# A change to a kernel

A Trainium2 kernel in raw Bass. Each change is traced through the code before it is run; then its result is given, and at the end why.

## The inputs

The reference program's inputs, by name, type and shape:

~~~text
L0_attn_hidden_states: float32 [2, 512, 256]
L0_attn_in_proj_w: float32 [1024, 256]
L0_attn_conv_w: float32 [512, 4]
L0_attn_conv_b: float32 [512]
L0_attn_x_proj_w: float32 [160, 512]
L0_attn_dt_proj_w: float32 [512, 128]
L0_attn_dt_proj_b: float32 [512]
L0_attn_A_log: float32 [512, 16]
L0_attn_D: float32 [512]
L0_attn_out_proj_w: float32 [256, 512]
L0_ffn_gate_w: float32 [64, 256]
L0_ffn_w13: float32 [64, 256, 256]
L0_ffn_w2: float32 [64, 256, 128]
~~~

## The kernel

This version passes the check below. Parts that the changes do not touch are left out, as marked.

~~~python
from contextlib import ExitStack
import concourse.bass as bass
from concourse import mybir
F32 = mybir.dt.float32
BF16 = mybir.dt.bfloat16
I32 = mybir.dt.int32
U32 = mybir.dt.uint32
ALU = mybir.AluOpType
ACT = mybir.ActivationFunctionType
AX = mybir.AxisListType
P = 128
B, L, DM = 2, 512, 256
DI, NS, DC, R = 512, 16, 4, 128
E, K, INTER = 64, 8, 128
T = B * L
NT = T // P
KD = DM // P
DT = DI // P
G = B * DT
UNITS = G * NS
TILES = T * K // P + E
WGU = KD * 2 * INTER
WCOL = WGU + DM
LAG = 3
EPS = 1e-5
C = 2
CW, CB, DTB, DSKIP, ALOG, NPAR = 0, DC, DC + 1, DC + 2, DC + 3, DC + 3 + NS
assert UNITS == P and TILES == 128 and NT == G and L == 512 and DM == 2 * P and 2 * INTER == DM
def program(nc, x, w_in, par, w_x, w_dt, w_out, w_gate, w_moe, out, bc_dram, slot_x, slot_y):
    with ExitStack() as ctx:
        def sb(name, shape, dt=F32):
            return ctx.enter_context(nc.sbuf_tensor(name, shape, dt))
        def sem(name):
            return ctx.enter_context(nc.semaphore(name))
        x_sb = sb("x_sb", [P, NT, DM])
        xT = sb("xT", [P, KD, T])
        win = sb("win", [P, KD, 2 * DI])
        xpad = sb("xpad", [P, B, DT, L + DC - 1])
        u = sb("u", [P, B, DT, L])
# ... lines 40 to 45 left out
        key = sb("key", [P, NT, E])
        dA = sb("dA", [P, 2, L])
        dbu = sb("dbu", [P, 2, L])
        hc = sb("hc", [P, 2, L])
        wx = sb("wx", [P, DT, R + 3 * 2 * NS])
        parts = sb("parts", [3 * 2 * NS, L], BF16)
        pick = sb("pick", [3 * 2 * NS, 2 * NS], BF16)
        wdt = sb("wdt", [P, DI])
        wout = sb("wout", [P, DT, DM])
        wgate = sb("wgate", [P, KD, E])
        ident = sb("ident", [P, P])
        ones = sb("ones", [P, P])
# ... lines 58 to 63 left out
        d_col = sb("d_col", [P, G, 1])
        dtb2 = sb("dtb2", [P, DT, 1])
        stats = sb("stats", [P, NT, 6])
        mv = sb("mv", [P, NT, 2])
# ... lines 68 to 73 left out
        m8 = sb("m8", [P, NT, K])
        k8 = sb("k8", [P, NT, K])
        c8 = sb("c8", [P, NT, K])
        slot = sb("slot", [P, NT * K], U32)
        slot_r = sb("slot_r", [P, NT * K], U32)
        n_tile = sb("n_tile", [E, 1])
        n_junk = sb("n_junk", [E, 8])
        base = sb("base", [E, 1])
        upto = sb("upto", [E, 1])
        tile_e = sb("tile_e", [1, TILES], I32)
        xg = sb("xg", [P, 2, 2, DM])
        th = sb("th", [P, 2, INTER])
        gt = sb("gt", [P, INTER])
        hp = sb("hp", [P, L])
        PS = [ctx.enter_context(nc.psum_tensor(f"bank{i}", [P, 512], F32)) for i in range(8)]
        zeros = bc[:, 0:2].rearrange("p a b l -> p (a b l)")
        wflat = wring[0:E].rearrange("p a b -> p (a b)")
        cum, cmp = wflat[:, 0:T], wflat[:, T:T + TILES]
        bcs = dbu
        dtr = hc
        xpad_f = xpad[:].rearrange("p b d l -> p (b d l)")[:, 0:G * L].rearrange("p (g l) -> p g l", g=G)
        sp_e = xpad_f
        z_sb = xpad_f
        sp_l = dtu
        hh = wdt[:].rearrange("p (a i) -> p a i", a=4)
        c8_junk = mask
        rest = hp
        xTs = x_sb[:, 0:2]
        ysb = x_sb[:, 2:6].rearrange("p (a b) d -> p a b d", a=2)
        w_all = wring[:].rearrange("p a b -> p (a b)")
        diag = w_all[:, 0:2 * K * P].rearrange("p (k q) -> p k q", k=2 * K)
        whole = [w_all[:, i * L:(i + 1) * L] for i in range(6)]
        hc_first = whole + [hc[:, 0], hc[:, 1]]
        hc_end = [hc[:, 0], hc[:, 1], xg[:, 0].rearrange("p j d -> p (j d)"), xg[:, 1].rearrange("p j d -> p (j d)")] + [
            f[:].rearrange("p t e -> p (t e)") for f in (prob, mask, key)] + [whole[4]]
        u_g = u[:].rearrange("p b d l -> p (b d) l")
        rows = [xT[:].rearrange("p k t -> p (k t)").rearrange("p (k d) -> p k d", k=K),
                win[:].rearrange("p k e -> p (k e)").rearrange("p (k d) -> p k d", k=K),
                dt_sb[:, 0:DT].rearrange("p g l -> p (g l)").rearrange("p (k d) -> p k d", k=K),
                dtu[:, 0:DT].rearrange("p g l -> p (g l)").rearrange("p (k d) -> p k d", k=K)]
        free = [xT[:].rearrange("p k t -> p (k t)"), win[:].rearrange("p k e -> p (k e)")]
        w_buf = [f[:, i * WCOL:(i + 1) * WCOL] for f in free for i in range(2)] + [wring[:, i] for i in range(4)]
        x_buf = [xg[:, 0], xg[:, 1]] + [f[:, 2 * WCOL:2 * WCOL + 2 * DM].rearrange("p (j d) -> p j d", j=2) for f in free]
        Y_ACC, ROW, H, XT, GU, YT = PS[0], [PS[1], PS[2]], PS[3], PS[4], [PS[5], PS[6]], PS[7]
        OUT = [PS[i][:, 0:DM] for i in (4, 5, 6, 7, 1, 2, 4, 5)]
        ld_x, ld_x1, ld_gate, ld_in, ld_par, ld_wx, ld_wdt, ld_wout = map(
            sem, "ld_x ld_x1 ld_gate ld_in ld_par ld_wx ld_wdt ld_wout".split())
        consts, zset = sem("consts"), sem("zset")
        zeroed = sem("zeroed")
        ln, sd_ready = sem("ln"), sem("sd_ready")
        xt_ps, xt_ready = sem("xt_ps"), sem("xt_ready")
        pe_r, rt, ac_r = sem("pe_r"), sem("rt"), sem("ac_r")
        in_ps, in_ready, in_tap = sem("in_ps"), sem("in_ready"), sem("in_tap")
        conv = [sem(f"conv{d}") for d in range(DT)]
        u_ready = sem("u_ready")
        bc_ps, bc_row, bc_st = map(sem, "bc_ps bc_row bc_st".split())
        bc_ld = [sem(f"bc_ld{q}") for q in range(NS // 4)]
        split, picked = sem("split"), sem("picked")
        row_ps = [sem("row_ps0"), sem("row_ps1")]
        row_ok = [sem("row_ok0"), sem("row_ok1")]
        dr_ps, dr_ready = sem("dr_ps"), sem("dr_ready")
        dt_ps, dt_abs, dt_max = sem("dt_ps"), sem("dt_abs"), sem("dt_max")
        sp_x, sp_s, sp_c, sp_ln, sp_v, a_exp, small = map(sem, "sp_x sp_s sp_c sp_ln sp_v a_exp small".split())
        scat, ld_res = sem("scat"), sem("ld_res")
        dA_ok, dbu_ok, dbv_ok, scan_ok, hc_ok, hp_ok, acc_ok, y_out, yz_ok = map(
            sem, "dA_ok dbu_ok dbv_ok scan_ok hc_ok hp_ok acc_ok y_out yz_ok".split())
        xg_ld = [sem(f"xg_ld{i}") for i in range(4)]
        w_ld = [sem(f"w_ld{i}") for i in range(8)]
        y_st = [sem("y_st0"), sem("y_st1")]
        t_ok, xc_ok, gu_ok, th_ok, gt_ok, hh_ok, ye_ok, yc_ok = map(
            sem, "t_ok xc_ok gu_ok th_ok gt_ok hh_ok ye_ok yc_ok".split())
        tick = sem("tick")
        g_ld = [sem(f"g_ld{i}") for i in range(4)]
        z_ps, z_ok, c8_ok = map(sem, "z_ps z_ok c8_ok".split())
        dg_ok, cb_ok, cb_out, o_ps, fin, o_st = map(sem, "dg_ok cb_ok cb_out o_ps fin o_st".split())
        x_t = x.rearrange("(t p) d -> p t d", p=P)
        out_t = out.rearrange("(t p) d -> p t d", p=P)
        slot_x_t = slot_x.rearrange("(i j p) d -> i p j d", j=2, p=P)
        slot_y_t = slot_y.rearrange("(i j p) d -> i p j d", j=2, p=P)
        bc_v = bc_dram.rearrange("(c n) l -> c n l", c=2)
        CONSTS = 6
        RT_SUB, RT_PROB, RT_MAX, RT_REP, RT_MASK = 2, 5, 5 + NT, 5 + 2 * NT, 6 + 2 * NT
        RT_CUM0, RT_CUM, RT_NT, RT_BASE, RT_UPTO, RT_POS, RT_CMP, RT_KEY = range(RT_MASK + 1, RT_MASK + 9)
        RT_K8 = RT_KEY + NT
        RT_SLOT, RT_SLOT1, RT_TILE = RT_K8 + 1, RT_K8 + 2, RT_K8 + 3
        SP_STEPS = 3
        G1, GH, G2, G3 = 1, DT - 1, G - 2, G - 1
        QG = NS // 2
        RING, PART = 8, 4
        LIGHT = 3 * QG
        V_HEAVY, V_LAST = (GH - G1) * LIGHT, (GH - G1) * LIGHT + 4 * QG
        assert V_LAST + (G2 - GH - 1) * LIGHT == TILES
        ZERO_DMAS = 16
        Z_BANK = [PS[i] for i in (4, 5, 6, 7, 1, 2, 4, 5)]
        Z_AFTER = (4, 5, 6, 7, 8, 9, 13, 14)
        PROJ = {9: (4, 0), 11: (4, 1), 13: (5, 0), 15: (5, 1), 17: (6, 0), 19: (6, 1), 21: (7, 0), 23: (7, 1),
                25: (6, 2), 27: (7, 2), 29: (4, 2), 30: (5, 2)}
        block = ctx.enter_context(nc.Block())
        def at(t, i):
            return t[:, bass.ds(i, 1)].rearrange("p a l -> p (a l)")
        @block.sync
        def _(sp):
            sp.dma_start(x_sb[:, 0:NT // 2], x_t[:, 0:NT // 2]).then_inc(ld_x, 16)
            sp.dma_start(x_sb[:, NT // 2:NT], x_t[:, NT // 2:NT]).then_inc(ld_x1, 16)
            sp.dma_start(wgate[:], w_gate.rearrange("(k p) e -> p k e", p=P)).then_inc(ld_gate, 16)
            sp.dma_start(win[:], w_in.rearrange("(k p) e -> p k e", p=P)).then_inc(ld_in, 16)
            sp.dma_start(pars[:], par.rearrange("(t p) n -> p t n", p=P)).then_inc(ld_par, 16)
            sp.wait_ge(zset, 1)
            n = TILES * P // ZERO_DMAS
            for i in range(ZERO_DMAS):
                sp.dma_start(slot_x[i * n:(i + 1) * n].rearrange("(p r) d -> p (r d)", p=P), zeros).then_inc(zeroed, 16)
                if i == 0:
                    sp.dma_start(wx[:], w_x.rearrange("(t p) n -> p t n", p=P)).then_inc(ld_wx, 16)
                    sp.dma_start(wdt[:], w_dt).then_inc(ld_wdt, 16)
            sp.dma_start(wout[:], w_out.rearrange("(t p) n -> p t n", p=P)).then_inc(ld_wout, 16)
            sp.wait_ge(bc_row, 1)
            sp.dma_start(bc_dram, bcs[0:2 * NS, 0]).then_inc(bc_st, 16)
            sp.wait_ge(bc_st, 16)
# ... lines 192 to 200 left out
            def load_w(v, j, wait=True):
                e = sp.value_load(tile_e[0:1, bass.ds(v, 1)], min_val=0, max_val=E - 1)
                if wait:
                    sp.wait_ge(ye_ok, v - 8 + LAG + 1 + C)
                sp.dma_start(w_buf[j], w_moe[bass.ds(e, 1)].rearrange("a p n -> p (a n)")).then_inc(w_ld[j], 16)
            def load_x(i, j):
                sp.dma_start(x_buf[j], slot_x_t[bass.ds(i, 1)].rearrange("a p j d -> p (a j) d")).then_inc(xg_ld[j], 16)
            def store_y(i, j):
                sp.dma_start(slot_y_t[bass.ds(i, 1)].rearrange("a p j d -> p (a j) d"), ysb[:, j]).then_inc(y_st[j], 16)
            sp.wait_ge(z_ps, G)
            for i in range(4):
                load_w(i, i, False)
# ... lines 213 to 217 left out
            def octet(O, last=False):
                for i in range(8):
                    if not last or i < 2:
                        load_w(8 * O + 5 + i, (5 + i) % 8)
                    if i % 2 and not last:
                        sp.wait_ge(t_ok, 8 * O + i + 1)
                        load_x(4 * O + 4 + i // 2, i // 2)
                    if i % 2:
                        sp.wait_ge(yc_ok, 8 * O + i + 1 + C)
                        store_y(4 * O + i // 2, i // 2 % 2)
# ... lines 228 to 244 left out
        def _(pool):
# ... lines 246 to 260 left out
            for t in range(NT):
                for k in range(K):
                    pool.indirect_dma_start(
                        slot_x, bass.IndirectOffsetOnAxis(ap=slot[:, t * K + k:t * K + k + 1], axis=0),
                        x_sb[:, t, :], None).then_inc(scat, 16)
            def spread_u(g, n, j):
                pool.wait_ge(scan_ok, g * NS + n + C - 1)
                pool.sem_inc(tick, 1)
                nc.gpsimd.tensor_tensor(dbu[:, j], at(dtu, g), bc[:, bass.ds(n, 1), 0].rearrange(
                    "p a l -> p (a l)"), ALU.mult).then_inc(dbu_ok, 1)
            def add_pair(r):
                pool.wait_ge(hc_ok, G1 * NS + 2 * r + 2 + C)
                pool.wait_ge(acc_ok, G1 * NS + 2 * r + C)
                nc.gpsimd.tensor_tensor(hp[:], hc[:, 0], hc[:, 1], ALU.add).then_inc(hp_ok, 1)
            def pair(g, q):
                for j in range(2):
                    spread_u(g, 2 * q + j, j)
                add_pair((g - G1) * QG + q - 1)
# ... lines 279 to 287 left out
            pool.wait_ge(y_st[1], 16 * (TILES // 4) + 16)
            pool.wait_ge(z_ps, G)
            pool.wait_ge(dA_ok, DT * NS)
            pool.wait_ge(dbu_ok, (DT - 1) * NS)
            pool.wait_ge(dbv_ok, NS)
            for t in range(NT):
                if t >= 4:
                    pool.wait_ge(cb_ok, K * (t - 2))
                for k in range(K):
                    pool.indirect_dma_start(
                        rows[t % 4][:, k, :], None, slot_y,
                        bass.IndirectOffsetOnAxis(ap=slot_r[:, t * K + k:t * K + k + 1], axis=0)).then_inc(g_ld[t % 4], 16)
        @block.vector
        def _(dve):
            def conv_block(d):
                dve.wait_ge(in_ready, 2 * d + 2)
                dve.wait_ge(in_tap, 2 * d + 2)
                for j in range(DC - 1):
                    if j:
                        dve.wait_ge(conv[d], j)
                    nc.vector.scalar_tensor_tensor(u[:, :, d], xpad[:, :, d, j:j + L], pars[:, d, CW + j:CW + j + 1],
                                                   u[:, :, d], ALU.mult, ALU.add).then_inc(conv[d], 1)
            for t in range(NT):
                if t % (NT // 2) == 0:
# ... lines 312 to 316 left out
            dve.wait_ge(ln, 2 * NT)
            nc.vector.tensor_scalar(ve[:], mv[:, :, 1], EPS, None, ALU.add).then_inc(ln, 1)
            dve.wait_ge(sd_ready, 1)
            nc.vector.reciprocal(rstd[:], sd[:]).then_inc(ln, 1)
            dve.wait_ge(ln, 2 * NT + 2)
            for t in range(NT):
                nc.vector.tensor_scalar(x_sb[:, t], x_sb[:, t], mv[:, t, 0:1], rstd[:, t:t + 1],
                                        ALU.subtract, ALU.mult).then_inc(ln, 1)
            for h in range(2):
                dve.wait_ge(xt_ps, 2 * h + 1)
                nc.vector.tensor_copy(xT[:, 0, h * 512:(h + 1) * 512], PS[2 * h][:]).then_inc(xt_ready, 1)
            logit = PS[4][:].rearrange("p (t e) -> p t e", t=NT)
            dve.wait_ge(pe_r, 1)
            nc.vector.tensor_reduce(mx[:], logit, AX.X, ALU.max).then_inc(rt, 1)
            dve.wait_ge(rt, 1)
            nc.vector.tensor_tensor(prob[:], logit, mx[:].unsqueeze(2).broadcast_to([P, NT, E]), ALU.subtract).then_inc(rt, 1)
            dve.wait_ge(ac_r, 1)
            nc.vector.tensor_reduce(sm[:], prob[:], AX.X, ALU.add).then_inc(rt, 1)
            dve.wait_ge(rt, 3)
            nc.vector.reciprocal(rs[:], sm[:]).then_inc(rt, 1)
# ... lines 337 to 344 left out
            dve.wait_ge(rt, RT_REP)
            nc.vector.tensor_scalar(mask[:], mask[:], 0.0, None, ALU.is_lt).then_inc(rt, 1)
            dve.wait_ge(ld_par, 16)
            dve.wait_ge(consts, CONSTS)
# ... lines 349 to 351 left out
            zrow = zeros[0:E, 0:512]
            nc.vector.tensor_tensor_scan(cum[:, 0:512], zrow, PS[5][0:E, :], 0.0, ALU.add, ALU.add).then_inc(rt, 1)
            dve.wait_ge(rt, RT_CUM0)
            nc.vector.tensor_tensor_scan(cum[:, 512:1024], zrow, PS[6][0:E, :], cum[:, 511:512], ALU.add, ALU.add).then_inc(rt, 1)
            dve.wait_ge(rt, RT_CUM)
            nc.vector.tensor_scalar(n_junk[:], thr[:], cum[:, T - 1:T], None, ALU.is_lt, ALU.add,
                                    accum_out=n_tile[:]).then_inc(rt, 1)
            dve.wait_ge(pe_r, 3)
            nc.vector.tensor_scalar(base[:], PS[4][0:E, 0:1], float(P), None, ALU.mult).then_inc(rt, 1)
            dve.wait_ge(rt, RT_NT)
            nc.vector.tensor_tensor(upto[:], PS[4][0:E, 0:1], n_tile[:], ALU.add).then_inc(rt, 1)
            dve.wait_ge(rt, RT_BASE)
            nc.vector.tensor_scalar(cum, cum, base[:], None, ALU.add).then_inc(rt, 1)
            dve.wait_ge(rt, RT_UPTO)
            nc.vector.tensor_scalar(cmp, tau[:], upto[:], None, ALU.is_ge).then_inc(rt, 1)
            dve.wait_ge(pe_r, 4)
            nc.vector.tensor_tensor(key[:].rearrange("p t e -> p (t e)"), mask[:].rearrange("p t e -> p (t e)"),
# ... lines 369 to 373 left out
            k8f = k8[:].rearrange("p t k -> p (t k)")
            nc.vector.tensor_scalar(slot[:], k8f, -1.0, None, ALU.add).then_inc(rt, 1)
            nc.vector.tensor_scalar(slot_r[:], k8f, float(LAG * P - 1), None, ALU.add).then_inc(rt, 1)
            dve.wait_ge(pe_r, 5)
            nc.vector.tensor_scalar(tile_e[:], PS[4][0:1, P:P + TILES], float(E - 1), None, ALU.min).then_inc(rt, 1)
            for d in range(1, DT):
                conv_block(d)
            nc.vector.tensor_tensor(pick[:], ident[0:3 * 2 * NS, 0:2 * NS], ident[0:3 * 2 * NS, 2 * NS:2 * 2 * NS], ALU.add).then_inc(picked, 1)
            dve.wait_ge(a_exp, 1)
            for b in range(B):
                nc.vector.tensor_scalar(a_neg[:, b * DT:(b + 1) * DT], a_pos[:], -1.0, None, ALU.mult).then_inc(small, 1)
                nc.vector.tensor_copy(d_col[:, b * DT:(b + 1) * DT], pars[:, :, DSKIP:DSKIP + 1]).then_inc(small, 1)
            nc.vector.tensor_scalar(dtb2[:], pars[:, :, DTB:DTB + 1], 2.0, None, ALU.mult).then_inc(small, 1)
            dve.wait_ge(small, 5)
            dve.wait_ge(picked, 1)
            nc.vector.tensor_tensor(pick[:], pick[:], ident[0:3 * 2 * NS, 2 * 2 * NS:3 * 2 * NS], ALU.add).then_inc(picked, 1)
            dve.wait_ge(split, 1)
            nc.vector.tensor_tensor(rest[0:3 * 2 * NS], PS[3][0:3 * 2 * NS, :], parts[:], ALU.subtract).then_inc(split, 1)
            dve.wait_ge(split, 2)
            for i in range(1, 3):
                lo = slice(i * 2 * NS, (i + 1) * 2 * NS)
                nc.vector.tensor_copy(parts[lo], rest[lo]).then_inc(split, 1)
            dve.wait_ge(split, 4)
            nc.vector.tensor_tensor(parts[lo], rest[lo], parts[lo], ALU.subtract).then_inc(split, 1)
            def over_zero(g):
                dve.wait_ge(dt_abs, g + 1)
                nc.vector.tensor_scalar(dt_sb[:, g], PS[4 + g % 4][:], dtb2[:, g % DT], 0.0, ALU.add, ALU.max).then_inc(dt_max, 1)
            def rounded(g):
                dve.wait_ge(sp_s, g + 1)
                nc.vector.scalar_tensor_tensor(sp_e[:, g], sp_l[:, g], -1.0, sp_e[:, g], ALU.add, ALU.subtract).then_inc(sp_c, 1)
            def softplus(g):
                dve.wait_ge(sp_ln, g + 1)
                nc.vector.tensor_tensor(sp_l[:, g], sp_l[:, g], sp_e[:, g], ALU.subtract).then_inc(sp_v, 1)
                dve.wait_ge(sp_v, SP_STEPS * g + 1)
                nc.vector.tensor_tensor(dt_sb[:, g], dt_sb[:, g], sp_l[:, g], ALU.add).then_inc(sp_v, 1)
                dve.wait_ge(sp_v, SP_STEPS * g + 2)
                nc.vector.tensor_tensor(dtu[:, g], dt_sb[:, g], u_g[:, g], ALU.mult).then_inc(sp_v, 1)
            for g in range(G):
                over_zero(g)
                if g:
                    rounded(g - 1)
            rounded(G - 1)
            dve.wait_ge(dt_max, G)
            for g in range(G):
                softplus(g)
            dve.wait_ge(sp_v, SP_STEPS * G)
            for s_ in (scan_ok, hc_ok, hh_ok):
                dve.sem_inc(s_, C)
            dve.sem_inc(y_out, 1)
            def spread_u(g, n, j):
                dve.wait_ge(scan_ok, g * NS + n + C - 1)
                nc.vector.tensor_tensor(dbu[:, j], at(dtu, g), bc[:, bass.ds(n, 1), 0].rearrange("p a l -> p (a l)"),
                                        ALU.mult).then_inc(dbv_ok, 1)
            def scan(g, n, j):
                s = g * NS + n
                dve.wait_ge(dA_ok, s + 1)
                dve.wait_ge(hc_ok, s + C)
                nc.vector.tensor_tensor_scan(H[:], dA[:, j], dbu[:, j], 0.0, ALU.mult, ALU.add).then_inc(scan_ok, 1)
            def times_c(g, n, j, ring=None):
                s = g * NS + n
                dve.wait_ge(scan_ok, s + C + 1)
                nc.vector.tensor_tensor(ring[n % RING] if ring else hc[:, j], H[:], bc[:, bass.ds(n, 1), 1].rearrange("p a l -> p (a l)"),
                                        ALU.mult).then_inc(hc_ok, 1)
            def finish_group(g):
                dve.wait_ge(acc_ok, (g + 1) * NS + C)
                nc.vector.scalar_tensor_tensor(at(u_g, g), at(u_g, g), at(d_col, g), Y_ACC[:], ALU.mult, ALU.add).then_inc(y_out, 1)
                dve.wait_ge(y_out, g + 2)
                nc.vector.tensor_tensor(at(u_g, g), at(u_g, g), at(z_sb, g), ALU.mult).then_inc(yz_ok, 1)
            def hidden(v, j4):
                j, w = (j4 + 1) % 2, (j4 + 3) % 4
                dve.wait_ge(th_ok, v + 1)
                dve.wait_ge(hh_ok, v + C)
                nc.vector.scalar_tensor_tensor(gt[:], th[:, j], 1.0, GU[j][:, 0:INTER], ALU.add, ALU.mult).then_inc(gt_ok, 1)
                dve.wait_ge(ye_ok, v - 1 + C)
                dve.wait_ge(gt_ok, v + 1)
                nc.vector.scalar_tensor_tensor(hh[:, w], gt[:], 0.5, GU[j][:, INTER:2 * INTER],
                                               ALU.mult, ALU.mult).then_inc(hh_ok, 1)
            def pair0(g, q, count, ring, after=None):
                for j in range(2):
                    n = 2 * q + j
                    if n % PART == 0 and (n >= RING or g == G3):
                        dve.wait_ge(acc_ok, g * NS + n - RING + PART + C)
                    dve.wait_ge(dbv_ok, count + n + 1)
                    scan(g, n, j)
                    if j == 0 or after is None:
                        spread_u(g, n + 1, 1 - j)
                    elif len(after):
                        spread_u(after[0], 0, 0)
                    times_c(g, n, j, ring)
# ... lines 463 to 486 left out
            def light(g, v, weights):
                for c in range(4):
                    unit(g, c, 0, [(v + 3 * c, 3 * c % 4), (v + 3 * c + 1, (3 * c + 1) % 4)], weights[0])
                    unit(g, c, 1, [(v + 3 * c + 2, (3 * c + 2) % 4)], weights[1])
                    if c == 0:
                        finish_group(g - 1)
                for c in range(4, QG):
                    unit(g, c, 0, [(v + 3 * c, 3 * c % 4), (v + 3 * c + 1, (3 * c + 1) % 4)], weights[0])
                    unit(g, c, 1, [(v + 3 * c + 2, (3 * c + 2) % 4)], weights[1])
            def row_c(m):
                dve.wait_ge(row_ps[1], m + 1)
                dve.wait_ge(hc_ok, (DT - 1) * NS + m + 1 + C)
                nc.vector.tensor_copy(bc[:, bass.ds(m, 1), 1].rearrange("p a l -> p (a l)"), ROW[1][:]).then_inc(row_ok[1], 1)
            def heavy(q, rows):
                v = V_HEAVY + 4 * q
                for j in range(2):
                    unit(GH, q, j, [(v + 2 * j, 2 * j), (v + 2 * j + 1, 2 * j + 1)], (4 + 2 * j, 5 + 2 * j))
                    if rows:
                        row_c(2 * q + j - 2)
            dve.wait_ge(z_ok, G)
            with dve.Fori(G1, GH) as g:
                light(g, (g - G1) * LIGHT, [((g - G1) * 2,), ((g - G1) * 2 + 1,)])
# ... lines 509 to 535 left out
            for k in range(K):
                if k:
                    dve.wait_ge(fin, k)
                nc.vector.scalar_tensor_tensor(x_sb[:, t], rows[t % 4][:, k], c8[:, t, k:k + 1], x_sb[:, t],
                                               ALU.mult, ALU.add).then_inc(fin, 1)
            dve.wait_ge(fin, K)
            dve.wait_ge(o_ps, 4)
            nc.vector.tensor_tensor(x_sb[:, t], x_sb[:, t], OUT[t], ALU.add).then_inc(fin, 1)
        @block.scalar
        def _(act):
            act.wait_ge(ln, 2 * NT + 1)
            nc.scalar.activation(sd[:], ve[:], ACT.Sqrt).then_inc(sd_ready, 1)
            for h in range(2):
                act.wait_ge(xt_ps, 2 * h + 2)
                nc.scalar.copy(xT[:, 1, h * 512:(h + 1) * 512], PS[2 * h + 1][:]).then_inc(xt_ready, 1)
            act.wait_ge(ld_par, 16)
            nc.scalar.activation(a_pos[:], pars[:, :, ALOG:ALOG + NS], ACT.Exp).then_inc(a_exp, 1)
            act.wait_ge(rt, RT_SUB)
            nc.scalar.activation(prob[:], prob[:], ACT.Exp).then_inc(ac_r, 1)
            act.wait_ge(consts, CONSTS)
            for i in range(G):
                d, b = i // B, i % B
                act.wait_ge(in_ps, i + 1)
                nc.scalar.copy(xpad[:, b, d, DC - 1:], PS[i % 4][:]).then_inc(in_ready, 1)
                nc.scalar.activation(u[:, b, d], PS[i % 4][:], ACT.Copy, scale=pars[:, d, CW + DC - 1:CW + DC]).then_inc(in_tap, 1)
            for d in range(DT):
                act.wait_ge(conv[d], DC - 1)
                nc.scalar.activation(u[:, :, d], u[:, :, d], ACT.Silu, bias=pars[:, d, CB:CB + 1]).then_inc(u_ready, 1)
            for b in range(B):
                act.wait_ge(bc_ps, b + 1)
                if b == 0:
                    nc.scalar.copy(bcs[0:2 * NS, b], PS[2][0:2 * NS, :]).then_inc(bc_row, 1)
                else:
                    nc.scalar.copy(parts[:], PS[3][0:3 * 2 * NS, :]).then_inc(split, 1)
            for b in range(B):
                act.wait_ge(dr_ps, b + 1)
                nc.scalar.copy(dtr[:, b], PS[b][:]).then_inc(dr_ready, 1)
            act.wait_ge(small, 5)
            for g in range(G):
                act.wait_ge(dt_ps, g + 1)
                nc.scalar.activation(sp_e[:, g], PS[4 + g % 4][:], ACT.Abs, bias=dtb2[:, g % DT]).then_inc(dt_abs, 1)
                act.wait_ge(dt_abs, g + 1)
                nc.scalar.activation(sp_e[:, g], sp_e[:, g], ACT.Exp, scale=-1.0).then_inc(sp_x, 1)
                act.wait_ge(sp_x, g + 1)
                nc.scalar.activation(sp_l[:, g], sp_e[:, g], ACT.Copy, bias=1.0).then_inc(sp_s, 1)
            for g in range(G):
                act.wait_ge(sp_c, g + 1)
                nc.scalar.activation(sp_l[:, g], sp_l[:, g], ACT.Ln).then_inc(sp_ln, 1)
            act.wait_ge(sp_v, SP_STEPS * G)
            for s_ in (xc_ok, yc_ok):
                act.sem_inc(s_, C)
            def decay(g, n, j):
                act.wait_ge(scan_ok, g * NS + n + C - 1)
                act.sem_inc(tick, 1)
                nc.scalar.activation(dA[:, j], at(dt_sb, g), ACT.Exp, scale=a_neg[:, bass.ds(g, 1), bass.ds(n, 1)].rearrange(
                    "p a l -> p (a l)")).then_inc(dA_ok, 1)
            def keep_z(g):
                act.wait_ge(z_ps, g + 1)
                nc.scalar.copy(z_sb[:, g], Z_BANK[g][:]).then_inc(z_ok, 1)
            for n in range(NS):
                decay(0, n, n % 2)
                if n in Z_AFTER:
                    keep_z(Z_AFTER.index(n))
            def copies(v, Q, j4):
                j, i = j4 % 2, j4 // 2
                act.wait_ge(ye_ok, v + C + 1)
                if j == 0:
                    act.wait_ge(y_st[i], Q * 16 + 16)
                nc.scalar.copy(ysb[:, i, j], YT[:, 0:DM]).then_inc(yc_ok, 1)
                act.wait_ge(t_ok, v + 1)
                act.wait_ge(gu_ok, v + C)
                nc.scalar.copy(xTs[:, j], XT[:, 0:DM]).then_inc(xc_ok, 1)
            def tanh(v, j):
                act.wait_ge(gu_ok, v + C + 1)
                act.wait_ge(hh_ok, v + C - 1)
                nc.scalar.activation(th[:, 1 - j], GU[1 - j][:, 0:INTER], ACT.Tanh, scale=0.5).then_inc(th_ok, 1)
            def row_b(m):
                act.wait_ge(row_ps[0], m + 1)
                act.wait_ge(dbu_ok, (DT - 1 - G1) * NS + m + 1)
                act.sem_inc(tick, 1)
                nc.scalar.copy(bc[:, bass.ds(m, 1), 0].rearrange("p a l -> p (a l)"), ROW[0][:]).then_inc(row_ok[0], 1)
            def light(g, Q):
                for m in range(LIGHT):
                    R, n = Q + m // 4, m // 3 * 2 + m % 3
                    copies(4 * R + m % 4, R, m % 4)
                    if m % 3 != 0:
                        decay(g + n // NS, n % NS, n % 2)
                    tanh(4 * R + m % 4, m % 2)
            def heavy(q, rows, after=None):
                for j4 in range(4):
                    copies(V_HEAVY + 4 * q + j4, V_HEAVY // 4 + q, j4)
                    if j4 == 1:
                        decay(GH, 2 * q + 1, 1)
                    elif j4 == 3:
                        decay(*(after or (GH, 2 * q + 2)), 0)
                    tanh(V_HEAVY + 4 * q + j4, j4 % 2)
                    if rows and j4 % 2:
                        row_b(2 * q + j4 // 2 - 2)
# ... lines 634 to 646 left out
            for j in range(2):
                act.wait_ge(ye_ok, TILES + j + C + 1)
                if j == 0:
                    act.wait_ge(y_st[0], (TILES // 4) * 16 + 16)
                nc.scalar.copy(ysb[:, 0, j], YT[:, 0:DM]).then_inc(yc_ok, 1)
            act.wait_ge(c8_ok, NT * K)
            act.wait_ge(ye_ok, TILES + 2 + C)
# ... lines 654 to 656 left out
            def output(t):
                nc.scalar.copy(x_sb[:, t], OUT[t]).then_inc(cb_out, 1)
            for t in range(NT - 1):
                for i in range(4):
# ... lines 661 to 666 left out
                    for k in (2 * i, 2 * i + 1):
                        if t:
                            act.wait_ge(cb_ok, (t - 1) * K + k + 1)
                        nc.scalar.activation(diag[:, t % 2 * K + k], ident[:], ACT.Copy, scale=c8[:, t, k:k + 1]).then_inc(dg_ok, 1)
            for t in range(4, NT - 1):
                act.wait_ge(o_ps, t - 3)
                output(t)
        @block.tensor
        def _(pe):
            pe.wait_ge(consts, CONSTS)
            for h in range(2):
                pe.wait_ge(ln, 2 * NT + 2 + (h + 1) * NT // 2)
                for k in range(KD):
                    for t in range(NT // 2):
                        mm = nc.tensor.transpose(PS[2 * h + k][:, t * P:(t + 1) * P],
                                                 x_sb[:, h * NT // 2 + t, k * P:(k + 1) * P], ident[:])
                    mm.then_inc(xt_ps, 1)
            pe.wait_ge(xt_ready, 4)
            pe.wait_ge(ld_gate, 16)
            for t in range(NT):
                for k in range(KD):
                    mm = nc.tensor.matmul(PS[4][:, t * E:(t + 1) * E], xT[:, k, t * P:(t + 1) * P], wgate[:, k],
                                          start=(k == 0), stop=(k == KD - 1))
            mm.then_inc(pe_r, 1)
            pe.wait_ge(ld_in, 16)
            def project_in(i):
                d, b = i // B, i % B
                if i >= 4:
                    pe.wait_ge(in_tap, i - 3)
                for k in range(KD):
                    mm = nc.tensor.matmul(PS[i % 4][:], win[:, k, d * P:(d + 1) * P], xT[:, k, b * L:(b + 1) * L],
                                          start=(k == 0), stop=(k == KD - 1))
                mm.then_inc(in_ps, 1)
            for i in range(4):
                project_in(i)
            pe.wait_ge(rt, RT_MASK)
            for t in range(NT):
                mm = nc.tensor.transpose(PS[5 + t // 4][0:E, t % 4 * P:(t % 4 + 1) * P], mask[:, t], ident[:])
            mm.then_inc(pe_r, 1)
            project_in(4)
            pe.wait_ge(rt, RT_NT)
            nc.tensor.matmul(PS[4][0:E, 0:1], tri[:], n_tile[:], start=True, stop=True).then_inc(pe_r, 1)
            project_in(5)
            pe.wait_ge(rt, RT_POS)
            for t in range(NT):
                mm = nc.tensor.transpose(PS[7][:, t * E:(t + 1) * E], cum[:, t * P:(t + 1) * P], ident[0:E, 0:E])
            mm.then_inc(pe_r, 1)
            pe.wait_ge(rt, RT_CMP)
            nc.tensor.matmul(PS[4][0:1, P:P + TILES], ones[0:E, 0:1], cmp, start=True, stop=True).then_inc(pe_r, 1)
            project_in(6)
            project_in(7)
            pe.wait_ge(ld_wx, 16)
            pe.wait_ge(in_tap, G)
            for k in range(DT):
                pe.wait_ge(u_ready, k + 1)
                for b in range(B):
                    mm = nc.tensor.matmul(PS[2 + b][0:3 * 2 * NS], wx[:, k, R:], u[:, b, k], start=(k == 0), stop=(k == DT - 1))
                    if k == DT - 1:
                        mm.then_inc(bc_ps, 1)
                for b in range(B):
                    mm = nc.tensor.matmul(PS[b][:], wx[:, k, 0:R], u[:, b, k], start=(k == 0), stop=(k == DT - 1))
                    if k == DT - 1:
                        mm.then_inc(dr_ps, 1)
            pe.wait_ge(ld_wdt, 16)
            pe.wait_ge(rt, RT_TILE)
            for g in range(G):
                pe.wait_ge(dr_ready, g // DT + 1)
                if g >= 4:
                    pe.wait_ge(dt_max, g - 3)
                nc.tensor.matmul(PS[4 + g % 4][:], wdt[:, g % DT * P:(g % DT + 1) * P], dtr[:, g // DT],
                                 start=True, stop=True).then_inc(dt_ps, 1)
            pe.wait_ge(dt_max, G)
            def project_z(i):
                d, b = i % DT, i // DT
                for k in range(KD):
                    mm = nc.tensor.matmul(Z_BANK[i][:], win[:, k, DI + d * P:DI + (d + 1) * P], xT[:, k, b * L:(b + 1) * L],
                                          start=(k == 0), stop=(k == KD - 1))
                mm.then_inc(z_ps, 1)
            for i in range(6):
                project_z(i)
            for s_ in (gu_ok, acc_ok, ye_ok):
                pe.sem_inc(s_, C)
            pe.sem_inc(cb_ok, K)
            for c in range(2):
                pe.sem_inc(row_ok[c], 1)
            def sum_states(g, n, ring, count):
                pe.wait_ge(hc_ok, g * NS + n + C + 1)
                if n == 0:
                    pe.wait_ge(y_out, g + 1)
                mm = nc.tensor.matmul(Y_ACC[:], ident[:], ring[n % RING], start=(n == 0), stop=True, skip_group_check=True)
                if count:
                    mm.then_inc(acc_ok, count)
            for n in range(NS - 2):
                sum_states(0, n, hc_first, PART if n % PART == PART - 1 else 2 if n == NS - 3 else 0)
                if n == 6:
                    pe.wait_ge(z_ok, 2)
                    project_z(6)
                    project_z(7)
            pe.wait_ge(z_ok, G)
            def tile_slot(O, i):
                v, j = 8 * O + i, i % 2
                down(v, (i + 5) % 8)
                if j == 0:
                    pe.wait_ge(xg_ld[i // 2], O * 16 + 16)
                pe.wait_ge(xc_ok, v + C)
                for k in range(KD):
                    mm = nc.tensor.transpose(XT[:, k * P:(k + 1) * P], x_buf[i // 2][:, j, k * P:(k + 1) * P], ident[:])
                mm.then_inc(t_ok, 1)
                w = (i + 7) % 8
                pe.wait_ge(w_ld[w], O * 16 + 16)
                pe.wait_ge(hh_ok, v + C - 1)
                for half in range(2):
                    for k in range(KD):
                        mm = nc.tensor.matmul(GU[1 - j][:, half * P:(half + 1) * P],
                                              w_buf[w][:, k * 2 * P + half * P:k * 2 * P + (half + 1) * P],
                                              xTs[:, 1 - j, k * P:(k + 1) * P], start=(k == 0), stop=(k == KD - 1))
                mm.then_inc(gu_ok, 1)
            def down(v, w):
                pe.wait_ge(hh_ok, v - 1 + C)
                pe.wait_ge(yc_ok, v + C)
                nc.tensor.matmul(YT[:, 0:DM], hh[:, w % 4], w_buf[w][:, WGU:], start=True, stop=True).then_inc(ye_ok, 1)
            def sum_pair(r, g=None):
                pe.wait_ge(hp_ok, r + 2)
                if g is not None:
                    pe.wait_ge(y_out, g + 1)
                nc.tensor.matmul(Y_ACC[:], ident[:], hp[:], start=(g is not None), stop=True,
                                 skip_group_check=True).then_inc(acc_ok, 2)
            def row(c, m):
                pe.wait_ge(row_ok[c], m + 1)
                nc.tensor.matmul(ROW[c][:], pick[:, bass.ds(c * NS + m, 1)].broadcast_to([3 * 2 * NS, P]), parts[:],
                                 start=True, stop=True).then_inc(row_ps[c], 1)
            def light(g, O):
                for m in range(LIGHT):
                    tile_slot(O + m // 8, m % 8)
                    if m % 3 == 2:
                        sum_pair((g - G1) * QG + m // 3 - 1, g if m // 3 == 1 else None)
            def heavy(o, begin):
                for i in range(8):
                    q = 2 * o + i // 4
                    tile_slot(V_HEAVY // 8 + o, i)
                    if i % 4 == 2:
                        sum_pair((GH - G1) * QG + q - 1, GH if begin and i > 4 else None)
                    if i > 3 or not begin:
                        row(i % 2, 2 * q + i % 4 // 2 - 2)
# ... lines 811 to 824 left out
            def combine(t, ks):
                if ks[0] == 0:
                    nc.tensor.matmul(OUT[t], ident[:], x_sb[:, t], start=False, stop=False)
                    pe.wait_ge(g_ld[t % 4], (t // 4 + 1) * 16 * K)
                for k in ks:
                    pe.wait_ge(dg_ok, t * K + k + 1)
                    nc.tensor.matmul(OUT[t], diag[:, t % 2 * K + k], rows[t % 4][:, k], start=False,
                                     stop=(k == K - 1 and t < 4)).then_inc(cb_ok, 1)
            def project_out(t, k):
                b, c = t // (L // P), t % (L // P)
                return nc.tensor.matmul(OUT[t], u[:, b, k, c * P:(c + 1) * P], wout[:, k], start=(k == 0),
                                        stop=(k == DT - 1 and t >= 4))
            pe.wait_ge(ld_wout, 16)
# ... lines 838 to 863 left out
def kernel(**inputs):
# ... lines 865 to 868 left out
    x = a["L0_attn_hidden_states"].reshape(T, DM)
    par = np.concatenate([a["L0_attn_conv_w"], a["L0_attn_conv_b"][:, None], a["L0_attn_dt_proj_b"][:, None],
                          a["L0_attn_D"][:, None], a["L0_attn_A_log"]], axis=1)
    w_x = a["L0_attn_x_proj_w"].T
# ... lines 873 to 882 left out
    args = [nc.dram_tensor(k, v.shape, F32, kind="ExternalInput").ap() for k, v in arrays.items()]
    out = nc.dram_tensor("out", (T, DM), F32, kind="ExternalOutput").ap()
    bc_dram = nc.dram_tensor("bc_dram", (2 * NS, L), F32).ap()
    slot_x = nc.dram_tensor("slot_x", (TILES * P, DM), F32).ap()
    slot_y = nc.dram_tensor("slot_y", ((TILES + 2) * P, DM), F32).ap()
# ... lines 888 to 891 left out
~~~

## The check

Each version is built for the chip and then run in the instruction-level simulator with its race detector on. The run must end, and the outputs must be finite and agree with the reference within bounds. A version can fail by a data race, a semaphore race, a deadlock, NaN or inf, wrong values, a read of memory that it has not written, or a refusal by the build. The simulator fills memory that was never written with NaN and refuses most reads of bytes that still belong to an earlier tile.

## Change 1, to the kernel above

~~~diff
--- before.py
+++ after.py
@@ -92,7 +92,6 @@
         bcs = dbu
         dtr = hc
         xpad_f = xpad[:].rearrange("p b d l -> p (b d l)")[:, 0:G * L].rearrange("p (g l) -> p g l", g=G)
-        sp_e = xpad_f
         z_sb = xpad_f
         sp_l = dtu
         hh = wdt[:].rearrange("p (a i) -> p a i", a=4)
@@ -103,6 +102,7 @@
         w_all = wring[:].rearrange("p a b -> p (a b)")
         diag = w_all[:, 0:2 * K * P].rearrange("p (k q) -> p k q", k=2 * K)
         whole = [w_all[:, i * L:(i + 1) * L] for i in range(6)]
+        sp_e = [dA[:, 0], dA[:, 1]] + whole
         hc_first = whole + [hc[:, 0], hc[:, 1]]
         hc_end = [hc[:, 0], hc[:, 1], xg[:, 0].rearrange("p j d -> p (j d)"), xg[:, 1].rearrange("p j d -> p (j d)")] + [
             f[:].rearrange("p t e -> p (t e)") for f in (prob, mask, key)] + [whole[4]]
@@ -164,8 +164,6 @@
         V_HEAVY, V_LAST = (GH - G1) * LIGHT, (GH - G1) * LIGHT + 4 * QG
         assert V_LAST + (G2 - GH - 1) * LIGHT == TILES
         ZERO_DMAS = 16
-        Z_BANK = [PS[i] for i in (4, 5, 6, 7, 1, 2, 4, 5)]
-        Z_AFTER = (4, 5, 6, 7, 8, 9, 13, 14)
         PROJ = {9: (4, 0), 11: (4, 1), 13: (5, 0), 15: (5, 1), 17: (6, 0), 19: (6, 1), 21: (7, 0), 23: (7, 1),
                 25: (6, 2), 27: (7, 2), 29: (4, 2), 30: (5, 2)}
         block = ctx.enter_context(nc.Block())
@@ -398,12 +396,15 @@
             def over_zero(g):
                 dve.wait_ge(dt_abs, g + 1)
                 nc.vector.tensor_scalar(dt_sb[:, g], PS[4 + g % 4][:], dtb2[:, g % DT], 0.0, ALU.add, ALU.max).then_inc(dt_max, 1)
+            def plus_one(g):
+                dve.wait_ge(sp_x, g + 1)
+                nc.vector.tensor_scalar(sp_l[:, g], sp_e[g], 1.0, None, ALU.add).then_inc(sp_s, 1)
             def rounded(g):
                 dve.wait_ge(sp_s, g + 1)
-                nc.vector.scalar_tensor_tensor(sp_e[:, g], sp_l[:, g], -1.0, sp_e[:, g], ALU.add, ALU.subtract).then_inc(sp_c, 1)
+                nc.vector.scalar_tensor_tensor(sp_e[g], sp_l[:, g], -1.0, sp_e[g], ALU.add, ALU.subtract).then_inc(sp_c, 1)
             def softplus(g):
                 dve.wait_ge(sp_ln, g + 1)
-                nc.vector.tensor_tensor(sp_l[:, g], sp_l[:, g], sp_e[:, g], ALU.subtract).then_inc(sp_v, 1)
+                nc.vector.tensor_tensor(sp_l[:, g], sp_l[:, g], sp_e[g], ALU.subtract).then_inc(sp_v, 1)
                 dve.wait_ge(sp_v, SP_STEPS * g + 1)
                 nc.vector.tensor_tensor(dt_sb[:, g], dt_sb[:, g], sp_l[:, g], ALU.add).then_inc(sp_v, 1)
                 dve.wait_ge(sp_v, SP_STEPS * g + 2)
@@ -411,7 +412,11 @@
             for g in range(G):
                 over_zero(g)
                 if g:
-                    rounded(g - 1)
+                    plus_one(g - 1)
+                if g > 1:
+                    rounded(g - 2)
+            plus_one(G - 1)
+            rounded(G - 2)
             rounded(G - 1)
             dve.wait_ge(dt_max, G)
             for g in range(G):
@@ -570,18 +575,21 @@
             for b in range(B):
                 act.wait_ge(dr_ps, b + 1)
                 nc.scalar.copy(dtr[:, b], PS[b][:]).then_inc(dr_ready, 1)
+            def keep_z(g):
+                act.wait_ge(z_ps, g + 1)
+                nc.scalar.copy(z_sb[:, g], PS[g % 4][:]).then_inc(z_ok, 1)
             act.wait_ge(small, 5)
             for g in range(G):
                 act.wait_ge(dt_ps, g + 1)
-                nc.scalar.activation(sp_e[:, g], PS[4 + g % 4][:], ACT.Abs, bias=dtb2[:, g % DT]).then_inc(dt_abs, 1)
+                nc.scalar.activation(sp_e[g], PS[4 + g % 4][:], ACT.Abs, bias=dtb2[:, g % DT]).then_inc(dt_abs, 1)
                 act.wait_ge(dt_abs, g + 1)
-                nc.scalar.activation(sp_e[:, g], sp_e[:, g], ACT.Exp, scale=-1.0).then_inc(sp_x, 1)
-                act.wait_ge(sp_x, g + 1)
-                nc.scalar.activation(sp_l[:, g], sp_e[:, g], ACT.Copy, bias=1.0).then_inc(sp_s, 1)
+                nc.scalar.activation(sp_e[g], sp_e[g], ACT.Exp, scale=-1.0).then_inc(sp_x, 1)
+                if g >= 4:
+                    keep_z(g - 4)
             for g in range(G):
                 act.wait_ge(sp_c, g + 1)
                 nc.scalar.activation(sp_l[:, g], sp_l[:, g], ACT.Ln).then_inc(sp_ln, 1)
-            act.wait_ge(sp_v, SP_STEPS * G)
+            act.wait_ge(sp_v, SP_STEPS * 2)
             for s_ in (xc_ok, yc_ok):
                 act.sem_inc(s_, C)
             def decay(g, n, j):
@@ -589,13 +597,10 @@
                 act.sem_inc(tick, 1)
                 nc.scalar.activation(dA[:, j], at(dt_sb, g), ACT.Exp, scale=a_neg[:, bass.ds(g, 1), bass.ds(n, 1)].rearrange(
                     "p a l -> p (a l)")).then_inc(dA_ok, 1)
-            def keep_z(g):
-                act.wait_ge(z_ps, g + 1)
-                nc.scalar.copy(z_sb[:, g], Z_BANK[g][:]).then_inc(z_ok, 1)
             for n in range(NS):
                 decay(0, n, n % 2)
-                if n in Z_AFTER:
-                    keep_z(Z_AFTER.index(n))
+                if 2 <= n < 6:
+                    keep_z(n + 2)
             def copies(v, Q, j4):
                 j, i = j4 % 2, j4 // 2
                 act.wait_ge(ye_ok, v + C + 1)
@@ -729,21 +734,35 @@
                         mm.then_inc(dr_ps, 1)
             pe.wait_ge(ld_wdt, 16)
             pe.wait_ge(rt, RT_TILE)
-            for g in range(G):
+            def project_dt(g):
                 pe.wait_ge(dr_ready, g // DT + 1)
                 if g >= 4:
                     pe.wait_ge(dt_max, g - 3)
                 nc.tensor.matmul(PS[4 + g % 4][:], wdt[:, g % DT * P:(g % DT + 1) * P], dtr[:, g // DT],
                                  start=True, stop=True).then_inc(dt_ps, 1)
+            def project_z(g):
+                d, b = g % DT, g // DT
+                if g == 2:
+                    pe.wait_ge(bc_row, 1)
+                if g == 3:
+                    pe.wait_ge(split, 2)
+                if g >= 4:
+                    pe.wait_ge(z_ok, g - 3)
+                for k in range(KD):
+                    mm = nc.tensor.matmul(PS[g % 4][:], win[:, k, DI + d * P:DI + (d + 1) * P], xT[:, k, b * L:(b + 1) * L],
+                                          start=(k == 0), stop=(k == KD - 1))
+                if g < 4:
+                    mm.then_inc(z_ps, 1)
+                if g == G - 1:
+                    mm.then_inc(z_ps, 4)
+            for g in range(4):
+                project_dt(g)
+            for g in range(4):
+                project_z(g)
+                project_dt(4 + g)
+            for g in range(4, G):
+                project_z(g)
             pe.wait_ge(dt_max, G)
-            def project_z(i):
-                d, b = i % DT, i // DT
-                for k in range(KD):
-                    mm = nc.tensor.matmul(Z_BANK[i][:], win[:, k, DI + d * P:DI + (d + 1) * P], xT[:, k, b * L:(b + 1) * L],
-                                          start=(k == 0), stop=(k == KD - 1))
-                mm.then_inc(z_ps, 1)
-            for i in range(6):
-                project_z(i)
             for s_ in (gu_ok, acc_ok, ye_ok):
                 pe.sem_inc(s_, C)
             pe.sem_inc(cb_ok, K)
@@ -758,10 +777,6 @@
                     mm.then_inc(acc_ok, count)
             for n in range(NS - 2):
                 sum_states(0, n, hc_first, PART if n % PART == PART - 1 else 2 if n == NS - 3 else 0)
-                if n == 6:
-                    pe.wait_ge(z_ok, 2)
-                    project_z(6)
-                    project_z(7)
             pe.wait_ge(z_ok, G)
             def tile_slot(O, i):
                 v, j = 8 * O + i, i % 2
~~~

### Trace

1. Hunks in order.
 - `sp_e` stops being a view of `xpad_f`. It becomes a list: `dA[:, 0]`, `dA[:, 1]`, then `whole[0..5]` of `wring`.
 - `Z_BANK` and `Z_AFTER` go.
 - DVE gains `plus_one(g)`, writing `sp_l[:, g]` and counting `sp_s`. `rounded` and `softplus` index the list, and the loop runs with a lag of 2.
 - ACT: `keep_z` now reads `PS[g % 4]`, with calls for 0..3 inside the dt loop. The Copy with bias 1.0 is removed.
 - ACT: the final wait drops from `SP_STEPS * G` (24) to 6. `keep_z(4..7)` follows `decay(0, 2..5)`.
 - PE: `project_dt` and `project_z` are interleaved, z in banks 0..3, with new waits on `bc_row`, `split` and `z_ok`. `z_ps` is raised 1,1,1,1 and then 4.
 - PE: the `project_z(6)`/`project_z(7)` block inside the `sum_states` loop, with its `pe.wait_ge(z_ok, 2)`, is removed.

2. Who held the bytes of `sp_e` before? `wflat` puts `cum` at columns 0..1023 and `cmp` at 1024..1151 of `wring`, and `whole[0..2]` overlaps them. PE reads both before `pe_r` 5. The first dt matmul follows PE's `pe.wait_ge(rt, RT_TILE)`, and `tile_e` waits `pe_r` 5. ACT's Abs for g waits `dt_ps`, so the old readers are done. No printed line uses `dA` before the softplus. The next writers are `decay(0, 0)` and `decay(0, 1)` into `dA`, and `times_c` into `hc_first`. `decay(0, 0)` waits `scan_ok >= 1`, and `scan_ok` is first raised by DVE's `dve.sem_inc(s_, C)` after `dve.wait_ge(sp_v, SP_STEPS * G)`. That line orders both reuses.

3. Does lowering ACT's wait to 6 release anything early? It gates `xc_ok` and `yc_ok`, and the decays behind them. PE's first `down` also waits `hh_ok >= v - 1 + C`, at least 1 for v = 0, and `hh_ok` is raised by DVE after `sp_v` 24. The Exp in decay still waits on `scan_ok`. Nothing escapes here.

4. DVE softplus order. g=0: `over_zero(0)`. g=1: `over_zero(1)`, `plus_one(0)` with `sp_x >= 1`. g=2: `over_zero(2)`, `plus_one(1)`, `rounded(0)` with `sp_s >= 1`. The tail is `plus_one(7)`, `rounded(6)`, `rounded(7)` with `sp_s >= 8`. `sp_s` and `sp_c` each reach 8. Ln g waits `sp_c >= g + 1`. The same-engine write then read of `sp_l` is covered by the `sp_s` wait. The formula is unchanged: add 1, subtract 1 minus e, then the correction. All operands are fp32 in SBUF, 512 columns, which is legal.

5. Does `keep_z` into `z_sb` (still `xpad_f`) meet a reader of `xpad`? The readers are the DVE taps. ACT waited `conv[d] >= 3` for every d before its Silu, earlier on the same queue. `sp_e` no longer lives there, so `keep_z(0)` during the softplus is clean.

6. First four z banks.
 - `project_z(0)` writes PS[0]. `project_dt(0)` already waited `dr_ready >= 1`, so dtr[:, 0] has been copied out.
 - `project_dt(4)` waits `dr_ready >= 2` before `project_z(1)` writes PS[1].
 - `project_z(2)` waits `bc_row`, the only read of PS[2].
 - `project_z(3)` waits `split >= 2`. ACT supplies 1, and the DVE subtract from PS[3], itself behind `split >= 1`, supplies 2. Both readers are done.
 - The sharing is sound, and each count can be met in only one way.

7. Deadlock in the interleave? `project_dt(4)` needs `dt_max >= 1`, which needs `dt_abs` 1, which needs `dt_ps` 1; that is earlier. ACT at g=4 waits `dt_ps >= 5`, issued after z0, then runs `keep_z(0)` with `z_ps >= 1`. At g=7 it needs `dt_ps` 8 and `z_ps` 4, both issued in the order z3, dt7. `project_z(4)` waits `z_ok >= 1` and `project_z(7)` waits `z_ok >= 4`. All are met. `z_ps` ends at 4 + 4 = 8, so the SP and Pool waits on `G` pass.

8. Now the second four. `project_z(4)` leaves z4 in PS[0], z5 in PS[1], z6 in PS[2] and z7 in PS[3]. The readers are `keep_z(4)` after `decay(0, 2)`, and so on to `keep_z(7)` after `decay(0, 5)`. PS[0] is `Y_ACC` and PS[3] is `H`. The old `Z_BANK` named neither. Who writes them while z4 and z7 wait?

9. PS[3]. `scan(0, 0)` executes `nc.vector.tensor_tensor_scan(H[:], dA[:, j], dbu[:, j], ...)`. Its printed waits are `dA_ok >= 1`, `hc_ok >= 2` and, from `pair0`, `dbv_ok`. None names `z_ok` or `z_ps`. DVE's `dve.wait_ge(z_ok, G)` stands just before the `Fori` for group G1. The calls for group 0 are not printed, so could an unseen wait protect H? `decay(0, 5)` waits `scan_ok >= 0 + 5 + C - 1 = 6`. With the starting 2, that means scans 0 to 3 have completed. `keep_z(7)` stands behind it on ACT's strict FIFO queue. So four scans into PS[3] must precede the read of z7. A DVE wait for `z_ok` 8 before the first scan could only hang, so no such line can rescue this.

10. Are those accesses ordered at all? PE's `project_z(7)` write of PS[3] waits only `z_ok >= 4`. ACT passes on to `decay(0, 0)` without any wait on `z_ps` above 4. DVE reaches `scan(0, 0)` through `dA_ok`, which carries no knowledge of z7. So the PE write and the DVE write of PS[3] have no edge. Next, `keep_z(7)` against `scan(0, 4)`: the latter needs `dA_ok >= 5` and `hc_ok >= 6`, and `decay(0, 5)` does not wait for it (that would take `scan_ok` 7). ACT's read of PS[3] and DVE's scans and `times_c` reads of H therefore run side by side. The Trainium skill's PSUM page says that two engines on one bank and quadrant at once raise a collision, even read against read.

11. PS[0] likewise. `sum_states(0, 0)` waits `hc_ok >= C + 1 = 3` and `y_out >= 1`, then writes `Y_ACC` with start. `hc_ok` 3 comes from `times_c(0, 0)`. `keep_z(4)` comes after `decay(0, 2)`, which waits `scan_ok >= 3`, the completion of `scan(0, 0)`. Neither orders the PE write after ACT's read. PE's `pe.wait_ge(z_ok, G)` stands after the 14 `sum_states` calls, too late. A second unordered pair results.

12. PS[1] and PS[2] become `ROW` banks only in the later `row` calls, after PE's `z_ok` wait. Those two close.

13. Weighing. The handshakes, the buffer moves and banks 0..3 for the first four z tiles hold. The fault is z7 and z4 parked in `H` and `Y_ACC` while group 0 starts to scan and sum. z7 would also be overwritten before it is copied, giving wrong gates, but the unordered bank accesses exist on every schedule and come earlier. A race report on PSUM bank 3, or on bank 0, is the expected first failure; wrong values rank second.

Verdict before the run: it fails with a data race (chance of passing: 3 in 100).

### Result

The version failed with a data race.

~~~text
PsumBankConflict: PSUM bank conflict (core 0): DVE WRITE(bank3) and the earlier PE WRITE(bank3) both use PSUM bank 3, partitions 0-31, and nothing orders them: the earlier instruction is PE instruction #106 and engine DVE is only synchronized with PE instructions through #98.
Prior Instruction I-4648 :  PE Matmult out=[dt.float32@bank3_set:[[512, 128], [1, 512]]] in=[dt.float32@xT_set+1536:[[2048, 128], [1, 512]], dt.float32@win_set+1920:[[2048, 128], [1, 128]]] start_tensor_calc=False stop_tensor_calc=True tile_size=(128, 128) tile_position=(0, 0)  update:S[z_ps]+=4
Current Instruction I-1282 : DVE TensorScalarPtr wait:S[hc_ok]>=2 out=[dt.float32@bank3_set:[[512, 128], [1, 512]]] in=[dt.float32@dA_set:[[1024, 128], [1, 512]], 0, dt.float32@dbu_set:[[1024, 128], [1, 512]]] op0=AluOpType.mult reverse0=False op1=AluOpType.add reverse1=False apply_transpose=False is_tensor_scalar_addr=False is_scalar_tensor_tensor=True is_tensor_tensor_scan=True negate_second_output=False  update:S[scan_ok]++1
~~~

## Trying a fix

Step 10 found this fault: PE #106, with `z_ps` += 4, is `project_z(7)` into bank 3, and DVE's `scan(0, 0)` into `H` knows PE only through #98. Step 11's bank 0 is the same slip. Banks 4 to 7 are free once `dt_max` counts their dt tile.

~~~diff
--- before.py
+++ after.py
@@ -578,5 +578,5 @@
             def keep_z(g):
                 act.wait_ge(z_ps, g + 1)
-                nc.scalar.copy(z_sb[:, g], PS[g % 4][:]).then_inc(z_ok, 1)
+                nc.scalar.copy(z_sb[:, g], PS[g][:]).then_inc(z_ok, 1)
             act.wait_ge(small, 5)
             for g in range(G):
@@ -748,7 +748,7 @@
                     pe.wait_ge(split, 2)
                 if g >= 4:
-                    pe.wait_ge(z_ok, g - 3)
+                    pe.wait_ge(dt_max, g + 1)
                 for k in range(KD):
-                    mm = nc.tensor.matmul(PS[g % 4][:], win[:, k, DI + d * P:DI + (d + 1) * P], xT[:, k, b * L:(b + 1) * L],
+                    mm = nc.tensor.matmul(PS[g][:], win[:, k, DI + d * P:DI + (d + 1) * P], xT[:, k, b * L:(b + 1) * L],
                                           start=(k == 0), stop=(k == KD - 1))
                 if g < 4:
~~~

Tiles z4 to z7 now stay out of `Y_ACC` and `H`. `dt_max >= g + 1` puts each behind both readers of its dt bank, and depends only on PE work issued earlier, so no cycle arises. Banks 0 to 3 are copied before ACT's first decay. PE's `z_ok` wait protects banks 4 to 7 before `tile_slot`. The remaining risk is a left-out reader of `wring` or `dA`, or one that relied on the old timing; it looks small. Chance of passing: 90 in 100.

The patched version passed the check.

The run confirms that `z4` to `z7` in banks 4 to 7 pass the check; it was not run on a chip. The patch cures the fault and keeps the interleave. It gives up reuse of banks 0 to 3: z4 now waits for `over_zero(4)` instead of `keep_z(0)`. Calling `keep_z(4)` to `keep_z(7)` before `decay(0, 0)` is another place, untested. The moves of banks 0 and 3 were not tested separately.

## Why change 1 failed

The deciding rule, from the message and the Trainium skill's PSUM page, is that two engines on one bank and quadrant must be ordered. Before the change, `Z_BANK` kept every z tile out of banks 0 and 3, so group 0 could scan and sum while z tiles still waited for their copies.

A chip would be harmed too. By the page, overlapping accesses raise `PSUM_COLLISION`. Even without overlap, a z7 already in bank 3 is lost to the scans that precede `keep_z(7)`, and a later matmul writes over `H` (not run).

The trace in hindsight. The forecast of the trace was right. Steps 8 to 10 decided it, and step 10 named the reported pair. Steps 9 and 10 lean on left-out group 0 calls. Step 9 excludes an unseen `z_ok` 8 wait by the hang it would cause, but not an unseen DVE wait on `z_ps`; the message settles that for the z7 matmul. Step 11's second fault, z4 in `Y_ACC` against `sum_states(0, 0)`, is not in the message and no run showed it alone; the patched version lacks it, because z4 moves to bank 4.

To carry over. When results are moved to other PSUM banks and their copies are spread into a later phase, list which tensors of that phase own those banks. Then check, bank by bank, that the first access of that tensor is ordered after the last copy out of that bank. A copy that waits for its matmul puts that access after the matmul as well.
